# Layer-1 key squares moved from GpSimd to ScalarE, with the norm matmuls on TensorE reordered

A Trainium2 kernel in raw Bass, reviewed for correctness before it was run.

## The reference

~~~python
import numpy as np
import jax
import jax.numpy as jnp
def _softmax(x, axis=-1):
    return jax.nn.softmax(x, axis=axis)
def _gelu(x):
    return jax.nn.gelu(x, approximate=True)
def _silu(x):
    return jax.nn.silu(x)
def _sigmoid(x):
    return jax.nn.sigmoid(x)
def _layernorm(x, axis=-1, eps=1e-05):
    m = jnp.mean(x, axis=axis, keepdims=True)
    v = jnp.var(x, axis=axis, keepdims=True)
    return (x - m) / jnp.sqrt(v + eps)
def _scatter_add(tgt, idx, src, axis=0):
    return tgt.at[idx].add(src)
def _segment_sum(src, seg, n):
    return jax.ops.segment_sum(src, seg, n)
kernel_name = 'mk_flamingo_gated_d2_seqx_r4_555cb6'
def setup_inputs(seed: int=0):
    np.random.seed(seed)
    _w = jnp.asarray
    def _rec_inputs():
        import jax
        import jax.numpy as jnp
        _rk = jax.random.key(seed)
        x = 7.22e-05 + 1 * jax.random.normal(jax.random.fold_in(_rk, 1), (1, 2048, 256), jnp.float32)
        _lenS = 2048 - jax.random.randint(jax.random.fold_in(_rk, 7), (1,), 0, max(1, 2048 // 4) + 1, jnp.int32)
        _lenS2 = 1601 - jax.random.randint(jax.random.fold_in(_rk, 8), (1,), 0, max(1, 1601 // 4) + 1, jnp.int32)
        _ctx_768P = jax.random.normal(jax.random.fold_in(_rk, 11), (1, 16, 192), jnp.float32)
        _ctx_768c = jax.random.dirichlet(jax.random.fold_in(_rk, 511), 0.3 * jnp.ones((16,), jnp.float32), (1, 1601))
        _ctx_768t = jnp.einsum('bsk,bkd->bsd', _ctx_768c, _ctx_768P)
        _ctx_768t = _ctx_768t * jax.lax.rsqrt(jnp.mean(jnp.square(_ctx_768t)) + 1e-12) * 0.953939
        ctx_768 = -0.000191848 + 0.999787 * (_ctx_768t + 0.3 * jax.random.normal(jax.random.fold_in(_rk, 611), (1, 1601, 192), jnp.float32))
        _g = jax.random.normal(jax.random.fold_in(_rk, 9001), (2, 2), jnp.float32)
        _g = jnp.sign(_g) * jnp.maximum(jnp.abs(_g), 1.0) + (_g == 0) * 1.0
        g_xattn = _g[0]
        g_ffn = _g[1]
        return (x, ctx_768, g_xattn, g_ffn)
    x, ctx_768, g_xattn, g_ffn = _rec_inputs()
    def _L0_xattn_setup():
        import jax, jax.numpy as jnp
        import numpy as np
        N_HEADS = 16
        key = jax.random.key(seed)
        ks = jax.random.split(key, 8)
        b, l, m = (8, 256, 256)
        d_embed, d_cross = (256, 192)
        s_q = 1.0 / np.sqrt(d_embed)
        s_kv = 1.0 / np.sqrt(d_cross)
        return {'x': jax.random.normal(ks[0], (b, l, d_embed), jnp.float32), 'y': jax.random.normal(ks[1], (b, m, d_cross), jnp.float32), 'Wq': jax.random.normal(ks[2], (d_embed, d_embed), jnp.float32) * s_q, 'bq': jax.random.normal(ks[3], (d_embed,), jnp.float32) * 0.01, 'Wkv': jax.random.normal(ks[4], (2 * d_embed, d_cross), jnp.float32) * s_kv, 'bkv': jax.random.normal(ks[5], (2 * d_embed,), jnp.float32) * 0.01, 'Wo': jax.random.normal(ks[6], (d_embed, d_embed), jnp.float32) * s_q, 'bo': jax.random.normal(ks[7], (d_embed,), jnp.float32) * 0.01}
    _L0_xattn_all = _L0_xattn_setup()
    _L0_xattn_in = {k: v for k, v in _L0_xattn_all.items() if k in ('Wq', 'bq', 'Wkv', 'bkv', 'Wo', 'bo')}
    del _L0_xattn_all
    def _L0_ffn_setup():
        import jax, jax.numpy as jnp
        import numpy as np
        B, S, H, F, E = (1, 512, 256, 512, 8)
        def _swiglu(x, wg, wu, wd):
            return jax.nn.silu(x @ wg.T) * (x @ wu.T) @ wd.T
        key = jax.random.key(seed)
        ks = jax.random.split(key, 8)
        sc = 1.0 / np.sqrt(H)
        scf = 1.0 / np.sqrt(F)
        return {'hidden_states': jax.random.normal(ks[0], (B, S, H), jnp.float32), 'gate_w': jax.random.normal(ks[1], (E, H), jnp.float32) * sc, 'shared_gate': jax.random.normal(ks[2], (F, H), jnp.float32) * sc, 'shared_up': jax.random.normal(ks[3], (F, H), jnp.float32) * sc, 'shared_down': jax.random.normal(ks[4], (H, F), jnp.float32) * scf, 'r_gate': jax.random.normal(ks[5], (E, F, H), jnp.float32) * sc, 'r_up': jax.random.normal(ks[6], (E, F, H), jnp.float32) * sc, 'r_down': jax.random.normal(ks[7], (E, H, F), jnp.float32) * scf}
    _L0_ffn_all = _L0_ffn_setup()
    _L0_ffn_in = {k: v for k, v in _L0_ffn_all.items() if k in ('gate_w', 'shared_gate', 'shared_up', 'shared_down', 'r_gate', 'r_up', 'r_down')}
    del _L0_ffn_all
    def _L1_xattn_setup():
        import jax, jax.numpy as jnp
        import numpy as np
        IMAGE_DIM = 256
        TEXT_DIM = 192
        NUM_HEADS = 16
        HEAD_DIM = IMAGE_DIM // NUM_HEADS
        key = jax.random.key(seed)
        ks = jax.random.split(key, 14)
        B, N, M = (4, 1024, 128)
        s_img = 1.0 / np.sqrt(IMAGE_DIM)
        s_txt = 1.0 / np.sqrt(TEXT_DIM)
        s_ff = 1.0 / np.sqrt(2 * IMAGE_DIM)
        return {'x': jax.random.normal(ks[0], (B, N, IMAGE_DIM), jnp.float32), 'y': jax.random.normal(ks[1], (B, M, TEXT_DIM), jnp.float32), 'Wq': jax.random.normal(ks[2], (IMAGE_DIM, IMAGE_DIM), jnp.float32) * s_img, 'bq': jax.random.normal(ks[3], (IMAGE_DIM,), jnp.float32) * s_img, 'Wk': jax.random.normal(ks[4], (TEXT_DIM, IMAGE_DIM), jnp.float32) * s_txt, 'bk': jax.random.normal(ks[5], (IMAGE_DIM,), jnp.float32) * s_txt, 'Wv': jax.random.normal(ks[6], (TEXT_DIM, IMAGE_DIM), jnp.float32) * s_txt, 'bv': jax.random.normal(ks[7], (IMAGE_DIM,), jnp.float32) * s_txt, 'W1': jax.random.normal(ks[8], (IMAGE_DIM, 2 * IMAGE_DIM), jnp.float32) * s_img, 'b1': jax.random.normal(ks[9], (2 * IMAGE_DIM,), jnp.float32) * s_img, 'W2': jax.random.normal(ks[10], (2 * IMAGE_DIM, IMAGE_DIM), jnp.float32) * s_ff, 'b2': jax.random.normal(ks[11], (IMAGE_DIM,), jnp.float32) * s_ff}
    _L1_xattn_all = _L1_xattn_setup()
    _L1_xattn_in = {k: v for k, v in _L1_xattn_all.items() if k in ('Wq', 'bq', 'Wk', 'bk', 'Wv', 'bv', 'W1', 'b1', 'W2', 'b2')}
    del _L1_xattn_all
    def _L1_ffn_setup():
        import jax, jax.numpy as jnp
        import numpy as np
        D_MODEL = 256
        N_EXPERTS = 8
        TOP_K = 2
        LN_EPS = 1e-05
        key = jax.random.key(seed)
        ks = jax.random.split(key, 8)
        B, S, d, E = (2, 512, D_MODEL, N_EXPERTS)
        f = 2 * d
        s_in = 0.02
        return {'x': jax.random.normal(ks[0], (B, S, d), jnp.float32), 'Wg': jax.random.normal(ks[1], (d, E), jnp.float32) * s_in, 'bg': jnp.zeros((E,), jnp.float32), 'W1': jax.random.normal(ks[2], (E, d, f), jnp.float32) * s_in, 'b1': jnp.zeros((E, f), jnp.float32), 'W2': jax.random.normal(ks[3], (E, f, d), jnp.float32) * s_in, 'b2': jnp.zeros((E, d), jnp.float32), 'gamma': jnp.ones((d,), jnp.float32), 'beta': jnp.zeros((d,), jnp.float32)}
    _L1_ffn_all = _L1_ffn_setup()
    _L1_ffn_in = {k: v for k, v in _L1_ffn_all.items() if k in ('Wg', 'bg', 'W1', 'b1', 'W2', 'b2', 'gamma', 'beta')}
    del _L1_ffn_all
    return {'x': x, 'ctx_768': ctx_768, 'g_xattn': g_xattn, 'g_ffn': g_ffn, 'L0_xattn_Wq': _L0_xattn_in['Wq'], 'L0_xattn_bq': _L0_xattn_in['bq'], 'L0_xattn_Wkv': _L0_xattn_in['Wkv'], 'L0_xattn_bkv': _L0_xattn_in['bkv'], 'L0_xattn_Wo': _L0_xattn_in['Wo'], 'L0_xattn_bo': _L0_xattn_in['bo'], 'L0_ffn_gate_w': _L0_ffn_in['gate_w'], 'L0_ffn_shared_gate': _L0_ffn_in['shared_gate'], 'L0_ffn_shared_up': _L0_ffn_in['shared_up'], 'L0_ffn_shared_down': _L0_ffn_in['shared_down'], 'L0_ffn_r_gate': _L0_ffn_in['r_gate'], 'L0_ffn_r_up': _L0_ffn_in['r_up'], 'L0_ffn_r_down': _L0_ffn_in['r_down'], 'L1_xattn_Wq': _L1_xattn_in['Wq'], 'L1_xattn_bq': _L1_xattn_in['bq'], 'L1_xattn_Wk': _L1_xattn_in['Wk'], 'L1_xattn_bk': _L1_xattn_in['bk'], 'L1_xattn_Wv': _L1_xattn_in['Wv'], 'L1_xattn_bv': _L1_xattn_in['bv'], 'L1_xattn_W1': _L1_xattn_in['W1'], 'L1_xattn_b1': _L1_xattn_in['b1'], 'L1_xattn_W2': _L1_xattn_in['W2'], 'L1_xattn_b2': _L1_xattn_in['b2'], 'L1_ffn_Wg': _L1_ffn_in['Wg'], 'L1_ffn_bg': _L1_ffn_in['bg'], 'L1_ffn_W1': _L1_ffn_in['W1'], 'L1_ffn_b1': _L1_ffn_in['b1'], 'L1_ffn_W2': _L1_ffn_in['W2'], 'L1_ffn_b2': _L1_ffn_in['b2'], 'L1_ffn_gamma': _L1_ffn_in['gamma'], 'L1_ffn_beta': _L1_ffn_in['beta']}
def reference(x, ctx_768, g_xattn, g_ffn, L0_xattn_Wq, L0_xattn_bq, L0_xattn_Wkv, L0_xattn_bkv, L0_xattn_Wo, L0_xattn_bo, L0_ffn_gate_w, L0_ffn_shared_gate, L0_ffn_shared_up, L0_ffn_shared_down, L0_ffn_r_gate, L0_ffn_r_up, L0_ffn_r_down, L1_xattn_Wq, L1_xattn_bq, L1_xattn_Wk, L1_xattn_bk, L1_xattn_Wv, L1_xattn_bv, L1_xattn_W1, L1_xattn_b1, L1_xattn_W2, L1_xattn_b2, L1_ffn_Wg, L1_ffn_bg, L1_ffn_W1, L1_ffn_b1, L1_ffn_W2, L1_ffn_b2, L1_ffn_gamma, L1_ffn_beta):
    import jax
    import jax.numpy as jnp
    def _L0_xattn_ref(x, y, Wq, bq, Wkv, bkv, Wo, bo):
        import jax, jax.numpy as jnp
        import numpy as np
        N_HEADS = 16
        b, l, d = x.shape
        m = y.shape[1]
        h = N_HEADS
        dh = d // h
        q = (jnp.einsum('bld,ed->ble', x, Wq) + bq).reshape(b, l, h, dh)
        kv = (jnp.einsum('bmc,ec->bme', y, Wkv) + bkv).reshape(b, m, h, 2 * dh)
        k, v = (kv[..., :dh], kv[..., dh:])
        scale = 1.0 / jnp.sqrt(jnp.asarray(dh, x.dtype))
        att = jax.nn.softmax(jnp.einsum('blhd,bmhd->blmh', q, k) * scale, axis=2)
        out = jnp.einsum('blmh,bmhd->blhd', att, v).reshape(b, l, d)
        return jnp.einsum('bld,ed->ble', out, Wo) + bo
    def _L0_ffn_ref(hidden_states, gate_w, shared_gate, shared_up, shared_down, r_gate, r_up, r_down):
        import jax, jax.numpy as jnp
        import numpy as np
        B, S, H, F, E = (1, 512, 256, 512, 8)
        def _swiglu(x, wg, wu, wd):
            return jax.nn.silu(x @ wg.T) * (x @ wu.T) @ wd.T
        b, s, h = hidden_states.shape
        x = hidden_states.reshape(-1, h)
        shared_out = _swiglu(x, shared_gate, shared_up, shared_down)
        logits = x @ gate_w.T
        top_id = jnp.argmax(logits, axis=-1)
        score = jax.nn.sigmoid(jnp.max(logits, axis=-1))
        xs = x * score[:, None]
        def body(acc, ws):
            wg, wu, wd, e = ws
            xe = jnp.where((top_id == e)[:, None], xs, 0.0)
            return (acc + _swiglu(xe, wg, wu, wd), None)
        acc0 = jnp.zeros_like(x)
        routed_out, _ = jax.lax.scan(body, acc0, (r_gate, r_up, r_down, jnp.arange(E)))
        return (shared_out + routed_out).reshape(b, s, h)
    def _L1_xattn_ref(x, y, Wq, bq, Wk, bk, Wv, bv, W1, b1, W2, b2):
        import jax, jax.numpy as jnp
        import numpy as np
        IMAGE_DIM = 256
        TEXT_DIM = 192
        NUM_HEADS = 16
        HEAD_DIM = IMAGE_DIM // NUM_HEADS
        B, N, _ = x.shape
        M = y.shape[1]
        q = (x @ Wq + bq).reshape(B, N, NUM_HEADS, HEAD_DIM)
        k = (y @ Wk + bk).reshape(B, M, NUM_HEADS, HEAD_DIM)
        v = (y @ Wv + bv).reshape(B, M, NUM_HEADS, HEAD_DIM)
        scale = 1.0 / np.sqrt(HEAD_DIM)
        scores = jnp.einsum('bnhd,bmhd->bhnm', q, k) * scale
        attn = jax.nn.softmax(scores, axis=-1)
        out = jnp.einsum('bhnm,bmhd->bnhd', attn, v).reshape(B, N, IMAGE_DIM)
        h = jax.nn.relu(out @ W1 + b1)
        return h @ W2 + b2
    def _L1_ffn_ref(x, Wg, bg, W1, b1, W2, b2, gamma, beta):
        import jax, jax.numpy as jnp
        import numpy as np
        D_MODEL = 256
        N_EXPERTS = 8
        TOP_K = 2
        LN_EPS = 1e-05
        logits = jnp.einsum('bsd,de->bse', x, Wg) + bg
        topk_vals, topk_idx = jax.lax.top_k(logits, TOP_K)
        topk_w = jax.nn.softmax(topk_vals, axis=-1)
        h = jax.nn.relu(jnp.einsum('bsd,edf->bsef', x, W1) + b1)
        eo = jnp.einsum('bsef,efd->bsed', h, W2) + b2
        sel = jnp.take_along_axis(eo, topk_idx[..., None], axis=2)
        mixed = jnp.sum(sel * topk_w[..., None], axis=2)
        y = mixed + x
        mu = jnp.mean(y, axis=-1, keepdims=True)
        var = jnp.mean(jnp.square(y - mu), axis=-1, keepdims=True)
        return gamma * (y - mu) * jax.lax.rsqrt(var + LN_EPS) + beta
    x = x + jnp.tanh(g_xattn[0]) * _L0_xattn_ref(_layernorm(x, axis=-1), ctx_768, L0_xattn_Wq, L0_xattn_bq, L0_xattn_Wkv, L0_xattn_bkv, L0_xattn_Wo, L0_xattn_bo)
    x = x + jnp.tanh(g_ffn[0]) * _L0_ffn_ref(_layernorm(x, axis=-1), L0_ffn_gate_w, L0_ffn_shared_gate, L0_ffn_shared_up, L0_ffn_shared_down, L0_ffn_r_gate, L0_ffn_r_up, L0_ffn_r_down)
    x = x + jnp.tanh(g_xattn[1]) * _L1_xattn_ref(_layernorm(x, axis=-1), ctx_768, L1_xattn_Wq, L1_xattn_bq, L1_xattn_Wk, L1_xattn_bk, L1_xattn_Wv, L1_xattn_bv, L1_xattn_W1, L1_xattn_b1, L1_xattn_W2, L1_xattn_b2)
    x = x + jnp.tanh(g_ffn[1]) * _L1_ffn_ref(_layernorm(x, axis=-1), L1_ffn_Wg, L1_ffn_bg, L1_ffn_W1, L1_ffn_b1, L1_ffn_W2, L1_ffn_b2, L1_ffn_gamma, L1_ffn_beta)
    return x
_drawn_inputs = setup_inputs
def setup_inputs(seed=0):
    import zlib
    import numpy as np
    out = dict(_drawn_inputs(seed))
    spreads = {'g_ffn': (-1.0, 0.2),
     'L1_ffn_bg': (0.0, 0.1),
     'L1_ffn_b1': (0.0, 0.1),
     'L1_ffn_b2': (0.0, 0.1),
     'L1_ffn_gamma': (1.0, 0.2),
     'L1_ffn_beta': (0.0, 0.1)}
    factors = {'L0_xattn_bq': 5.741, 'L0_xattn_bo': 2.877, 'L1_xattn_bq': 4.734, 'L1_xattn_bk': 8.0}
    for name, (base, spread) in spreads.items():
        noise = np.random.default_rng([zlib.crc32(name.encode()), seed]).standard_normal(out[name].shape)
        drawn = base * np.exp(spread * noise) if base else spread * noise
        out[name] = jnp.asarray(drawn.astype(out[name].dtype))
    for name, factor in factors.items():
        out[name] = (out[name] * factor).astype(out[name].dtype)
    return out
~~~

## The kernel before

This version passed the check below.

Parts that the change does not touch are left out, as marked.

~~~python
from contextlib import ExitStack
import concourse.bass as bass
from concourse import mybir
F32 = mybir.dt.float32
BF16 = mybir.dt.bfloat16
I32 = mybir.dt.int32
U32 = mybir.dt.uint32
ALU = mybir.AluOpType
ACT = mybir.ActivationFunctionType
AX = mybir.AxisListType
P = 128
S, D = 2048, 256
M, C = 1601, 192
H, DH = 16, 16
F, E = 512, 8
EPS = 1e-5
SCALE = 1.0 / DH ** 0.5
NT = S // P
KD = D // P
NC = -(-M // P)
MP = NC * P
CH = C // 2
QB = 512
NB = S // QB
TB = QB // P
HG = 4
NG = H // HG
KB = MP // 4
KLAST = M - 3 * KB
VW = 32
ROWS = 6 * DH
SHIFT = 3
STEPS = NG * NC * 2
SB = 3
KC = KB // 4
MW = (M - 1) // 4 + 1
SAFE = 40.0
KSLOT = [0, 1, 2, 0, 1, 0]
QSLOT = [0, 1, 2, 1, 2, 2]
RUNS = [(0, 0, 0, 3), (3, 0, 1, 2), (5, 0, 2, 1)]
NL = 2 * (S // P) // 4
# ... lines 42 to 51 left out
def build(nc, a, out, stage=99):
    ctx = ExitStack()
    with ctx:
        def sb(name, shape, dt=F32):
            return ctx.enter_context(nc.sbuf_tensor(name, shape, dt))
        layers = [Layer(0), Layer(1)]
        k_img = [nc.dram_tensor(f"k_img{l}", [3, DH, H, MP], BF16).ap() for l in range(2)]
        q_img = [nc.dram_tensor(f"q_img{l}", [3, DH, H, S], BF16).ap() for l in range(2)]
        shift_dram = [nc.dram_tensor(f"shift{l}", [SHIFT, H, S], BF16).ap() for l in range(2)]
        list_x = [nc.dram_tensor(f"list_x{l.n}", [(l.tiles + 1) * P, D], F32).ap() for l in layers]
        list_y = [nc.dram_tensor(f"list_y{l.n}", [l.tiles * P, D], F32).ap() for l in layers]
# ... lines 63 to 162 left out
        for i in range(2):
            for j in range(3):
                part1[i][j], at = view(work, at, [KD, KB], BF16)
        full1, rest1 = [None] * 2, None
        full1[0], at = view(work, at, [KD, KB])
        full1[1], _ = view(work, 0, [KD, KB])
        rest1, _ = view(work, KD * QB, [KD, KB])
        squares1, _ = view(arena, (E + 1) * (2 * KD * F + 4 * D), [KD, KB], BF16)
        TS = 2 * NT
        lg = sb("lg", [P, NT, E])
# ... lines 173 to 188 left out
        ps = ctx.enter_context(nc.psum_tensor("ps", [P, 8, 512], F32))
        sems = {}
        def sem(name):
            if name not in sems:
                sems[name] = nc.alloc_semaphore(name)
# ... lines 194 to 208 left out
        def keep(name):
            if name not in kept:
                kept[name] = nc.alloc_semaphore(name)
# ... lines 212 to 221 left out
        def load_wv(eng, l):
            for k in range(2):
                eng.dma_start(wv[0:CH, k, :], a[f"wv{l}"][k * CH:(k + 1) * CH, :]).then_inc(s_wv[l], 16)
            eng.dma_start(wv[CH:CH + 1, 1, :], a[f"bv{l}"].rearrange("(a n) -> a n", a=1)).then_inc(s_wv[l], 16)
        def project_k(l, ko, n, bank):
            for ki in range(2):
                last = nc.tensor.matmul(ps[:, bank, 0:KB], wk[0:CH + ki, ki, ko * P:(ko + 1) * P],
                                        ctxT[0:CH + ki, ki, n * KB:(n + 1) * KB], start=(ki == 0), stop=(ki == 1))
            return last
        def norm_sums(out, sq, c):
# ... lines 232 to 259 left out
        def pad_v(chain):
            chain(nc.gpsimd.memset(v_aug[:, :, :, DH:VW], 0.0))
            chain(nc.gpsimd.memset(v_aug[:, 0:NC - 1, :, DH:DH + 1], 1.0))
            chain(nc.gpsimd.memset(v_aug[0:M - (NC - 1) * P, NC - 1, :, DH:DH + 1], 1.0))
        def ones_row(pool, n=1):
            nc.gpsimd.memset(k2[ROWS:ROWS + SHIFT, 0, :], 0.0).then_inc(s_kones, 1)
            pool.wait_ge(s_kones, 2 * n - 1)
            nc.gpsimd.memset(k2[ROWS:ROWS + SHIFT, 0, 0:M], 1.0).then_inc(s_kones, 1)
            pool.wait_ge(s_kones, 2 * n)
        def spread_ones(eng, done, n=1):
            eng.wait_ge(s_kones, 2 * n)
            eng.dma_start(k2[ROWS:ROWS + SHIFT, 1:H, :],
                          k2[ROWS:ROWS + SHIFT, 0:1, :].broadcast_to([SHIFT, H - 1, MP])).then_inc(done, 16)
        def consts_dve():
# ... lines 274 to 278 left out
            for l in range(2):
                nc.vector.memset(norms[l][:, :], 0.0).then_inc(s_set, 1)
        def consts_pool(pool):
            chain = Chain(pool, "const_chain")
            chain(nc.gpsimd.memset(ident[:, :], 0.0))
            nc.gpsimd.affine_select(out=ident[:, :], in_=ident[:, :], compare_op=ALU.not_equal, fill=1.0,
                                    base=0, pattern=[[-1, P]], channel_multiplier=1).then_inc(s_id, 1)
            chain(nc.gpsimd.memset(below[:, :], 0.0))
            nc.gpsimd.affine_select(out=below[:, :], in_=below[:, :], compare_op=ALU.is_ge, fill=1.0,
                                    base=0, pattern=[[-1, P]], channel_multiplier=1)
            nc.gpsimd.iota(iota8[:, :], pattern=[[1, E]], base=0, channel_multiplier=0,
                           allow_small_or_imprecise_dtypes=True)
            nc.gpsimd.iota(iota_tile[:, :], pattern=[[P, 48]], base=0, channel_multiplier=0,
                           allow_small_or_imprecise_dtypes=True)
        def norm_rows(step, src, dst, n=TB):
# ... lines 294 to 299 left out
            step(nc.vector.tensor_scalar(var_e[:, 0:n], mv[:, 0:n, 1], EPS, None, ALU.add))
            nc.vector.tensor_scalar(var_h[:, 0:n], var_e[:, 0:n], -0.5, None, ALU.mult)
            step(nc.vector.tensor_scalar(half_bits[:, 0:n], var_e[:, 0:n].bitcast(I32), 1, None,
                                         ALU.logical_shift_right))
            step(nc.vector.tensor_scalar(root_bits[:, 0:n], half_bits[:, 0:n], -1.0, float(0x5F3759DF), ALU.mult,
                                         ALU.add))
            for _ in range(4):
                step(nc.vector.tensor_tensor(newton[:, 0:n], rstd[:, 0:n], rstd[:, 0:n], ALU.mult))
                step(nc.vector.tensor_tensor(newton[:, 0:n], newton[:, 0:n], var_h[:, 0:n], ALU.mult))
                step(nc.vector.scalar_tensor_tensor(out=rstd[:, 0:n], in0=newton[:, 0:n], scalar=1.5,
                                                    in1=rstd[:, 0:n], op0=ALU.add, op1=ALU.mult))
            for t in range(n):
                last = nc.vector.tensor_scalar(dst(t), src(t), mv[:, t, 0:1], rstd[:, t:t + 1], ALU.subtract,
                                               ALU.mult)
            return last
        def attention(L):
# ... lines 316 to 328 left out
            items += [("q", b) for b in range(NB)]
            width = lambda n: KB if items[n][0] == "k" else QB
            def load_q2(eng, at, g, done=None):
                cols = bass.ds(at, QB)
# ... lines 333 to 339 left out
            with nc.Block() as block:
                @block.sync
                def _(sp):
# ... lines 343 to 348 left out
                    if l == 0:
# ... lines 350 to 354 left out
                        load_wk(sp, 0)
                        for i, cols in enumerate([slice(0, 2 * KB), slice(2 * KB, M)]):
                            for k in range(2):
                                sp.dma_start(ctxT[0:CH, k, cols], a["ctxT"][k * CH:(k + 1) * CH, cols]
# ... lines 359 to 455 left out
                def _(pe):
# ... lines 457 to 465 left out
                    def item(n):
# ... lines 467 to 469 left out
                        else:
                            pe.wait_ge(s_xtc, b + 1)
                        for ko in range(KD):
                            if n >= 2:
                                pe.wait_ge(s_hi, KD * (n - 2) + ko + 1)
                            bank = 4 + 2 * (n % 2) + ko
                            if kind == "k":
                                last = project_k(0, ko, b, bank)
                            else:
                                for ki in range(KD):
                                    last = nc.tensor.matmul(ps[:, bank, :], wq[:, ki, ko * P:(ko + 1) * P],
                                                            xnT[b % 2][:, ki, :], start=(ki == 0), stop=(ki == KD - 1))
                            last.then_inc(s_pr, 1)
# ... lines 483 to 539 left out
                def _(dve):
# ... lines 541 to 585 left out
                    chain(nc.vector.tensor_reduce(tops[0:1, 0:2], ps[0:1, 4, 0:2 * P].rearrange("p (a b) -> p a b", a=2),
                                                  AX.X, ALU.max))
                    chain(nc.vector.tensor_tensor(tops[0:1, 2:3], tops[0:1, 0:1], tops[0:1, 1:2], ALU.mult))
                    chain(nc.vector.tensor_scalar(unsafe[0:1, :], tops[0:1, 2:3], SAFE * SAFE, None, ALU.is_gt))
                @block.gpsimd
                def _(pool):
                    if l == 0:
                        ones_row(pool)
                        consts_pool(pool)
                    for n in range(len(items)):
                        if n >= 2:
                            pool.wait_ge(s_nrm, n - 1)
                        pool.wait_ge(s_full, KD * (n + 1))
                        nc.gpsimd.tensor_tensor(squares[:, n % 2, :, 0:width(n)], full[n % 2][:, :, 0:width(n)],
                                                full[n % 2][:, :, 0:width(n)], ALU.mult).then_inc(s_sq, 1)
                        if l == 0 and n == 0:
                            pad_v(Chain(pool, "v_pad_chain"))
            s_hq, s_ms, s_mm, s_mt, s_mc, s_mo, s_md = (
                sem(f"head_q{l}"), sem(f"max_scores{l}"), sem(f"max_taken{l}"), sem(f"max_turned{l}"),
# ... lines 605 to 696 left out
            NU = 2 + (4 if L.mlp else 0)
            def use(b, k):
                return (b - 1) * NU + k + 1
            with nc.Block() as block:
                @block.tensor
                def _(pe):
                    def scores(b, w):
                        g, c = divmod(w, NC)
                        if c == 0:
                            pe.wait_ge(s_q2[g], (b + 1) * 16 * 4)
                            if isinstance(b, int) and b == 0:
                                keys_in(pe, [g])
                        for half in range(2):
                            u = 2 * w + half
                            buf = 2 * (u % SB)
                            last_read = u - SB if u >= SB else max(v for v in range(STEPS) if v % SB == u % SB) - STEPS
                            if not (isinstance(b, int) and b == 0 and u < SB):
                                pe.wait_ge(s_exp, b * STEPS + last_read + 1)
                            for j in range(2):
# ... lines 716 to 719 left out
                    def weigh(b, w):
                        g, c = divmod(w, NC)
                        pe.wait_ge(s_exp, b * STEPS + 2 * w + 2)
                        peeled = isinstance(b, int) and b == 0
                        if c == 0 and not (peeled and g < 2):
                            pe.wait_ge(s_u, b * NG + g - 1)
                            if g == 1:
# ... lines 727 to 754 left out
                    def tail(b, w):
                        k = 4 if L.mlp else 0
                        if L.mlp and 5 <= w < 9:
                            hidden(b - 1, w - 5, use(b, w - 5))
                        elif 9 <= w < 13:
# ... lines 760 to 777 left out
                def _(act):
                    def body(b, first):
                        for u in range(STEPS):
                            w, half = divmod(u, 2)
                            buf = 2 * (u % SB)
                            act.wait_ge(s_qk, b * STEPS + u + 1)
                            if half == 0 and not (first and w < 2):
                                act.wait_ge(s_pv, b * NG * NC + w - 1)
                            nc.scalar.activation(probs[:, w % 2, 2 * half:2 * half + 2, :], ps[:, buf:buf + 2, :],
# ... lines 787 to 791 left out
                def _(dve):
                    tg = tgate[:, l:l + 1]
                    def group(b, g):
# ... lines 795 to 801 left out
                        dve.wait_ge(s_inv, n)
                        if g >= 2 or not (isinstance(b, int) and b == 0):
                            dve.wait_ge(s_oc[g % 2], (b * (NG // 2) + g // 2) * 16 * HG)
                        nc.vector.tensor_tensor(o_norm[:, g % 2, :], pv_sb, sums, ALU.mult).then_inc(s_on, 1)
                        dve.drain()
                    def tail(b, now, first_group=None):
# ... lines 808 to 815 left out
                        for pair in range(2):
# ... lines 817 to 822 left out
                            nc.vector.scalar_tensor_tensor(out=rows, in0=y_tmp.rearrange("p (t d) -> p t d", d=D),
                                                           scalar=tg, in1=rows, op0=ALU.mult,
                                                           op1=ALU.add).then_inc(s_xup[pair], 1)
                            dve.wait_ge(s_xup[pair], now + 1)
# ... lines 827 to 848 left out
                def _(sp):
                    def gather_heads(b, g):
                        later = g == 0 and not (isinstance(b, int) and b == 0)
                        sp.wait_ge(s_on, b * NG + g + 1)
                        if later:
# ... lines 854 to 887 left out
        def moe(L):
            l = L.n
            NTL, T = L.tiles, L.slots
# ... lines 891 to 900 left out
                        eng.dma_start(dst[:, e, :, :], w.rearrange("(k p) n -> p k n", p=P)).then_inc(s_e[e], 16)
                else:
                    eng.dma_start(w_gate[:, e, :, :], a["ew1"][e].rearrange("(k p) n -> p k n", p=P)).then_inc(s_e[e], 16)
                    eng.dma_start(w_down[:, e, :, :], a["ew2"][e].rearrange("(k p) n -> p k n", p=P)).then_inc(s_e[e], 16)
                    eng.dma_start(eb1[:, e, :], spread(a["eb1"][e], F)).then_inc(s_e[e], 16)
                    eng.dma_start(eb2[:, e, :], spread(a["eb2"][e], D)).then_inc(s_e[e], 16)
            rxT = [view(work, i * KD * QB, [KD, QB])[0] for i in range(2)]
            s_kp, s_kf, s_kh, s_ks, s_kn = (sem(f"k1_projected{l}"), sem(f"k1_full{l}"), sem(f"k1_high{l}"),
                                            sem(f"k1_squared{l}"), sem(f"k1_summed{l}"))
            s_kr, s_km, s_kl, s_kd = (sem(f"k1_rest{l}"), sem(f"k1_mid{l}"), sem(f"k1_low{l}"),
                                      [sem(f"k1_parts_out{l}_{i}") for i in range(2)])
            with nc.Block() as block:
                @block.sync
                def _(sp):
                    sp.dma_start(rw[:, :, :], a[f"rw{l}"].rearrange("(k p) n -> p k n", p=P)).then_inc(s_w, 16)
                    if l == 1:
                        sp.dma_start(rb[:, :], spread(a["rb1"], E)).then_inc(s_w, 16)
                        sp.dma_start(gamma[:, :], spread(a["gamma"], D)).then_inc(s_w, 16)
                        sp.dma_start(beta[:, :], spread(a["beta"], D)).then_inc(s_w, 16)
                    for e in ([E] if l == 0 else []) + list(range(E)):
                        load_expert(sp, e)
                    if l == 0:
                        sp.dma_start(list_x[0][0:S, :].rearrange("(t p) d -> p t d", p=P), xn[:, :, :]
                                     ).then_inc(s_sh, 16)
                        for n in range(4):
                            sp.wait_ge(s_kl, n + 1)
                            store_parts(sp, k_img[1], part1[n % 2], slice(n * KB, (n + 1) * KB), False, s_kd[n % 2])
                        for i in range(2):
                            sp.wait_ge(s_kd[i], 96)
                    for q in s_e:
                        sp.wait_ge(q, 16 * (3 if l == 0 else 4))
                @block.tensor
                def _(pe):
                    pe.wait_ge(s_w, 16 if l == 0 else 64)
                    def logits(b):
                        pe.wait_ge(s_xtc, b + 1)
                        for t in range(TB):
                            n = b * TB + t
                            for k in range(KD):
                                last = nc.tensor.matmul(ps[:, 4, n * E:(n + 1) * E],
                                                        rxT[b % 2][:, k, t * P:(t + 1) * P], rw[:, k, :],
                                                        start=(k == 0), stop=(k == KD - 1), skip_group_check=True)
                        if b == NB - 1:
                            last.then_inc(s_lg, 1)
                    def k_item(n):
                        for ko in range(KD):
                            if n or ko:
                                pe.wait_ge(s_kh, n * KD + ko)
                            project_k(1, ko, n, 7).then_inc(s_kp, 1)
                    def k_norm(n):
                        pe.wait_ge(s_ks, n + 1)
                        norm_sums(ps[:, 3, n * 4 * H:(n + 1) * 4 * H], squares1, KC).then_inc(s_kn, 1)
                    for b in range(NB):
                        if b >= 2:
                            pe.wait_ge(s_xtc, b - 1)
                        for t in range(TB):
                            for k in range(KD):
                                last = nc.tensor.transpose(ps[:, 2 * (b % 2) + k, t * P:(t + 1) * P],
                                                           xn[:, b * TB + t, k * P:(k + 1) * P], ident[:, :])
                        last.then_inc(s_xt, 1)
                        if b:
                            logits(b - 1)
                    logits(NB - 1)
                    if l == 0:
                        k_item(0)
                    pe.wait_ge(s_oh, 1)
                    nc.tensor.matmul(ps[:, 5, 0:T * E], below[:, :], oh[:, 0:T, :], start=True, stop=True)
                    nc.tensor.matmul(ps[:, 6, 0:T * E], ones[:, :], oh[:, 0:T, :], start=True, stop=True
                                     ).then_inc(s_cnt, 1)
                    if l == 0:
                        k_norm(0)
                        for n in range(1, 4):
                            k_item(n)
                            k_norm(n)
                @block.scalar
                def _(act):
                    for b in range(NB):
                        act.wait_ge(s_xt, b + 1)
                        nc.scalar.activation(rxT[b % 2], ps[:, 2 * (b % 2):2 * (b % 2) + 2, :],
                                             ACT.Copy).then_inc(s_xtc, 1)
                    def k_item(n):
                        for ko in range(KD):
                            act.wait_ge(s_kp, n * KD + ko + 1)
                            if n == 1 and ko == 0:
                                act.wait_ge(s_lg, 1)
                            if n >= 2 and ko == 0:
                                act.wait_ge(s_kl, n - 1)
                                act.wait_ge(s_ks, n - 1)
                                act.wait_ge(s_kd[n % 2], 48)
                            nc.scalar.activation(full1[n % 2][:, ko, :], ps[:, 7, 0:KB], ACT.Copy).then_inc(s_kf, 1)
                            nc.scalar.activation(part1[n % 2][0][:, ko, :], ps[:, 7, 0:KB], ACT.Copy).then_inc(s_kh, 1)
                    if l == 0:
                        k_item(0)
                    act.wait_ge(s_mx, 1)
                    if l == 0:
                        nc.scalar.activation(wts[:, 0, :], mx[:, :, 0], ACT.Exp, scale=-1.0).then_inc(s_ex, 1)
                        for n in range(1, 4):
                            k_item(n)
                    else:
                        nc.scalar.activation(wts[:, 0, :], wts[:, 2, :], ACT.Exp).then_inc(s_ex, 1)
                @block.vector
                def _(dve):
                    chain = Chain(dve, f"route_chain{l}")
                    dve.wait_ge(s_lg, 1)
                    logit_ps = ps[:, 4, 0:NT * E].rearrange("p (t e) -> p t e", e=E)
                    if l == 0:
                        chain(nc.vector.tensor_copy(lg[:, :, :], logit_ps))
                    else:
                        chain(nc.vector.tensor_tensor(lg[:, :, :], logit_ps,
                                                      rb[:, :].unsqueeze(1).broadcast_to([P, NT, E]), ALU.add))
                    for t in range(NT):
                        last = nc.vector.max(mx[:, t, :], lg[:, t, :])
                    chain(last)
                    for t in range(NT):
                        last = nc.vector.max_index(ix[:, t, :], mx[:, t, :], lg[:, t, :])
                    chain(last)
                    if l == 1:
                        chain(nc.vector.tensor_tensor(wts[:, 2, :], mx[:, :, 1], mx[:, :, 0], ALU.subtract))
                    chain(nc.vector.tensor_copy(ixf[:, :, :], ix[:, :, :]))
                    for i in range(T):
                        last = nc.vector.tensor_scalar(oh[:, i, :], iota8[:, :], ixf[:, i % NT, i // NT:i // NT + 1],
                                                       None, ALU.is_equal)
                        if i == 0:
                            last.then_inc(s_mx, 1)
                    last.then_inc(s_oh, 1)
                    dve.wait_ge(s_ex, 1)
                    chain(nc.vector.tensor_scalar(wts[:, 1, :], wts[:, 0, :], 1.0, None, ALU.add))
                    chain(nc.vector.reciprocal(wts[:, 2, :], wts[:, 1, :]))
                    if l == 1:
                        chain(nc.vector.tensor_tensor(wts[:, 1, :], wts[:, 0, :], wts[:, 2, :], ALU.mult))
                    else:
                        dve.wait_ge(s_sh, 16)
                        for t in range(NT):
                            last = nc.vector.tensor_scalar(xn[:, t, :], xn[:, t, :], wts[:, 2, t:t + 1], None, ALU.mult)
                        last.then_inc(s_xs, 1)
                    dve.wait_ge(s_cnt, 1)
                    before = ps[:, 5, 0:T * E].rearrange("p (t e) -> p t e", e=E)
                    tots = ps[:, 6, 0:T * E].rearrange("p (t e) -> p t e", e=E)
                    chain(nc.vector.tensor_copy(tot[:, 0:T, :], tots))
                    chain(nc.vector.tensor_copy(scan[0][:, 0:T, :], tots))
                    i, step = 0, 1
# ... lines 1042 to 1050 left out
                    chain(nc.vector.tensor_copy(padc[:, 0, :], padi[:, 1, :]))
                    chain(nc.vector.tensor_copy(ends[0][:, :], padc[:, 0, :]))
                    j, step = 0, 1
                    while step < E:
                        nc.vector.tensor_copy(ends[1 - j][:, 0:step], ends[j][:, 0:step])
                        chain(nc.vector.tensor_tensor(ends[1 - j][:, step:E], ends[j][:, step:E],
                                                      ends[j][:, 0:E - step], ALU.add))
                        j, step = 1 - j, 2 * step
                    end = ends[j]
                    chain(nc.vector.tensor_tensor(padc[:, 1, :], end[:, :], padc[:, 0, :], ALU.subtract))
                    chain(nc.vector.tensor_tensor(other[:, 0:T, :], incl[:, 0:T, :], tot[:, 0:T, :], ALU.subtract))
                    chain(nc.vector.tensor_tensor(incl[:, 0:T, :], before, other[:, 0:T, :], ALU.add))
                    chain(nc.vector.tensor_tensor(other[:, 0:T, :], incl[:, 0:T, :],
                                                  padc[:, 1, :].unsqueeze(1).broadcast_to([P, T, E]), ALU.add))
                    chain(nc.vector.tensor_tensor(incl[:, 0:T, :], other[:, 0:T, :], oh[:, 0:T, :], ALU.mult))
                    chain(nc.vector.tensor_reduce(slotf[:, 0:T], incl[:, 0:T, :], AX.X, ALU.add))
                    nc.vector.tensor_scalar(slot[:, 0:T], slotf[:, 0:T], float(L.shared * P), None, ALU.add
                                            ).then_inc(s_slot, 1)
                    routed = NTL - L.shared
                    chain(nc.vector.memset(tilef[:, :], float(E)))
                    tv = tilef[:, L.shared:NTL]
                    chain(nc.vector.memset(tv, 0.0))
                    for e in range(E - 1):
                        chain(nc.vector.scalar_tensor_tensor(out=tv, in0=iota_tile[:, 0:routed], scalar=end[:, e:e + 1],
                                                             in1=tv, op0=ALU.is_ge, op1=ALU.add))
                    chain(nc.vector.tensor_copy(tile_e[:, :], tilef[:, :]))
                    if l == 0:
                        for n in range(4):
                            dve.wait_ge(s_kh, KD * (n + 1))
                            nc.vector.tensor_tensor(rest1, full1[n % 2], part1[n % 2][0], ALU.subtract
                                                    ).then_inc(s_kr, 1)
                            dve.wait_ge(s_kr, n + 1)
                            nc.vector.tensor_copy(part1[n % 2][1], rest1).then_inc(s_km, 1)
                            dve.wait_ge(s_km, n + 1)
                            nc.vector.tensor_tensor(part1[n % 2][2], rest1, part1[n % 2][1], ALU.subtract
                                                    ).then_inc(s_kl, 1)
                            dve.wait_ge(s_kl, n + 1)
                        dve.wait_ge(s_kn, 4)
                        nc.vector.tensor_reduce(norms[1][0:KC, 0:4],
                                                ps[0:KC, 3, 0:4 * 4 * H].rearrange("p (n x) -> p n x", n=4),
                                                AX.X, ALU.max)
                @block.gpsimd
                def _(pool):
                    pool.wait_ge(s_slot, 1)
                    if l == 0:
                        pool.wait_ge(s_xs, 1)
                    for i in range(T):
                        nc.gpsimd.indirect_dma_start(
                            out=list_x[l], out_offset=bass.IndirectOffsetOnAxis(ap=slot[:, i:i + 1], axis=0),
                            in_=xn[:, i % NT, :], in_offset=None).then_inc(s_send, 16)
                    if l == 0:
                        for n in range(4):
                            pool.wait_ge(s_kf, KD * (n + 1))
                            if n:
                                pool.wait_ge(s_kn, n)
                            nc.gpsimd.tensor_tensor(squares1, full1[n % 2], full1[n % 2], ALU.mult).then_inc(s_ks, 1)
                    pool.wait_ge(s_send, 16 * T)
            s_ld = [sem(f"rows_in{l}_{i}") for i in range(2)]
            s_st = [sem(f"rows_out{l}_{i}") for i in range(2)]
            s_t, s_tc, s_gu, s_ga, s_h = (sem(f"tile_T{l}"), sem(f"tile_Tc{l}"), sem(f"tile_gu{l}"),
                                          sem(f"tile_act{l}"), sem(f"tile_h{l}"))
            s_ht, s_hc, s_dn, s_y = sem(f"tile_hT{l}"), sem(f"tile_hTc{l}"), sem(f"tile_down{l}"), sem(f"tile_y{l}")
            s_first = sem(f"tile_b1{l}")
            with nc.Block() as block:
                @block.sync
                def _(sp):
                    def load(i, par, first=False):
                        at = i * P if first else sp.snap(i * P)
                        if not first:
                            sp.wait_ge(s_t, i - 1)
                        sp.dma_start(rows_in[par], list_x[l][bass.ds(at, P), :]).then_inc(s_ld[par], 16)
                    def store(i, par):
                        at = i * P if isinstance(i, int) else sp.snap(i * P)
                        sp.wait_ge(s_y, i + 1)
                        sp.dma_start(list_y[l][bass.ds(at, P), :], rows_out[par]).then_inc(s_st[par], 16)
                    load(0, 0, True)
                    load(1, 1, True)
                    with sp.Fori(0, NTL // 2) as pair:
                        for par in range(2):
                            load(pair * 2 + par + 2, par)
                            store(pair * 2 + par, par)
                    store(NTL - 1, 0)
                    sp.wait_ge(s_st[0], 16 * (NTL // 2 + 1))
                    sp.wait_ge(s_st[1], 16 * (NTL // 2))
                    for i in range(2):
                        sp.wait_ge(s_ld[i], 16 * (NTL // 2 + 1))
                @block.tensor
                def _(pe):
                    def expert(i):
                        return pe.value_load(tile_e[0:1, bass.ds(i, 1)], min_val=0, max_val=L.experts - 1)
                    def turn_rows(i, par, half):
                        pe.wait_ge(s_ld[par], 16 * (half + 1))
                        for k in range(KD):
                            last = nc.tensor.transpose(ps[:, par, k * P:(k + 1) * P],
                                                       rows_in[par][:, k * P:(k + 1) * P], ident[:, :])
                        last.then_inc(s_t, 1)
                    def up(i, par):
                        e = expert(i)
                        pe.wait_ge(s_tc, i + 1)
                        for n, w in enumerate([w_gate, w_up] if l == 0 else [w_gate]):
                            for k in range(KD):
                                last = nc.tensor.matmul(ps[:, 2 + 2 * par + n, :], rowsT[par][:, k, :],
                                                        w[:, bass.ds(e, 1), k, :].rearrange("p a n -> p (a n)"),
                                                        start=(k == 0), stop=(k == KD - 1))
                        last.then_inc(s_gu, 1)
                    def turn_hidden(i, par):
# ... lines 1157 to 1205 left out
                def _(dve):
# ... lines 1207 to 1210 left out
                    def hidden(i, par):
                        if l == 0:
                            dve.wait_ge(s_ga, i + 1)
                            nc.vector.tensor_tensor(hid[par], act_g[par], ps[:, 3 + 2 * par, :], ALU.mult
                                                    ).then_inc(s_h, 1)
                        else:
# ... lines 1217 to 1260 left out
            with nc.Block() as block:
                @block.gpsimd
                def _(pool):
                    for t in range(NT):
                        for k in range(L.top):
                            i = k * NT + t
                            nc.gpsimd.indirect_dma_start(
                                out=got[k][:, t, :], out_offset=None, in_=list_y[l],
                                in_offset=bass.IndirectOffsetOnAxis(ap=slot[:, i:i + 1], axis=0)
                            ).then_inc(s_back[t // TB], 16)
                        if l == 0 and t == 0:
                            ones_row(pool, 2)
                    if l == 0:
                        pad_v(Chain(pool, "v_pad_chain1"))
                @block.tensor
                def _(pe):
# ... lines 1277 to 1304 left out
                def _(dve):
                    tg = tgate[:, 2 + l:3 + l]
                    chain = Chain(dve, f"back_chain{l}")
                    if l == 1:
                        nc.vector.tensor_scalar(gamma[:, :], gamma[:, :], tg, None, ALU.mult)
                        chain(nc.vector.tensor_scalar(beta[:, :], beta[:, :], tg, None, ALU.mult))
                    for b in range(NB):
                        ts = slice(b * TB, (b + 1) * TB)
                        dve.wait_ge(s_back[b], 16 * TB * L.top)
                        if l == 0:
                            dve.wait_ge(s_ysh[b], 16)
                            chain(nc.vector.tensor_tensor(got[0][:, ts, :], got[0][:, ts, :], got[1][:, ts, :], ALU.add))
                            chain(nc.vector.scalar_tensor_tensor(
                                out=x[:, ts, :].rearrange("p t d -> p (t d)"),
                                in0=got[0][:, ts, :].rearrange("p t d -> p (t d)"), scalar=tg,
                                in1=x[:, ts, :].rearrange("p t d -> p (t d)"), op0=ALU.mult, op1=ALU.add))
                            continue
                        for t in range(b * TB, (b + 1) * TB):
                            last = nc.vector.scalar_tensor_tensor(out=xn[:, t, :], in0=got[0][:, t, :],
                                                                  scalar=wts[:, 2, t:t + 1], in1=xn[:, t, :],
                                                                  op0=ALU.mult, op1=ALU.add)
                        chain(last)
                        for t in range(b * TB, (b + 1) * TB):
                            last = nc.vector.scalar_tensor_tensor(out=got[0][:, t, :], in0=got[1][:, t, :],
                                                                  scalar=wts[:, 1, t:t + 1], in1=xn[:, t, :],
                                                                  op0=ALU.mult, op1=ALU.add)
                        chain(last)
                        chain(norm_rows(chain, lambda t: got[0][:, b * TB + t, :], lambda t: got[0][:, b * TB + t, :]))
                        gb = gamma[:, :].unsqueeze(1).broadcast_to([P, TB, D])
                        bb = beta[:, :].unsqueeze(1).broadcast_to([P, TB, D])
                        chain(nc.vector.tensor_tensor(got[0][:, ts, :], got[0][:, ts, :], gb, ALU.mult))
                        chain(nc.vector.tensor_tensor(x[:, ts, :], x[:, ts, :], bb, ALU.add))
                        nc.vector.tensor_tensor(x[:, ts, :], x[:, ts, :], got[0][:, ts, :], ALU.add).then_inc(s_xf, 1)
# ... lines 1338 to 1345 left out
        for L in layers:
# ... lines 1347 to 1353 left out
            n += 1
            if n == stage and n < 4:
                return dump()
def layout(inputs, np):
# ... lines 1358 to 1380 left out
def kernel(**inputs):
# ... lines 1382 to 1386 left out
    aps = {k[3:]: nc.dram_tensor(k, v.shape, mybir.dt.from_np(v.dtype), kind="ExternalInput").ap()
           for k, v in arrays.items()}
    out = nc.dram_tensor("out_x", (1, S, D), F32, kind="ExternalOutput").ap()
# ... lines 1390 to 1393 left out
~~~

## The change

While layer 0's expert routing runs, the kernel also projects layer 1's keys and sums their squares for the softmax safety bound. This version squares each projected half on ScalarE, straight from PSUM bank 7, so GpSimd only has to issue the scatter DMAs. TensorE issues each norm sum one item late, after the next item's projections, so that it need not stand waiting at `k_norm`'s own `s_ks` wait. The semaphore counts are rescaled to two increments per item.

~~~diff
--- before.py
+++ after.py
@@ -947,9 +947,9 @@
                             if n or ko:
                                 pe.wait_ge(s_kh, n * KD + ko)
                             project_k(1, ko, n, 7).then_inc(s_kp, 1)
                     def k_norm(n):
-                        pe.wait_ge(s_ks, n + 1)
+                        pe.wait_ge(s_ks, KD * (n + 1))
                         norm_sums(ps[:, 3, n * 4 * H:(n + 1) * 4 * H], squares1, KC).then_inc(s_kn, 1)
                     for b in range(NB):
                         if b >= 2:
                             pe.wait_ge(s_xtc, b - 1)
@@ -967,12 +967,12 @@
                     nc.tensor.matmul(ps[:, 5, 0:T * E], below[:, :], oh[:, 0:T, :], start=True, stop=True)
                     nc.tensor.matmul(ps[:, 6, 0:T * E], ones[:, :], oh[:, 0:T, :], start=True, stop=True
                                      ).then_inc(s_cnt, 1)
                     if l == 0:
-                        k_norm(0)
                         for n in range(1, 4):
                             k_item(n)
-                            k_norm(n)
+                            k_norm(n - 1)
+                        k_norm(3)
                 @block.scalar
                 def _(act):
                     for b in range(NB):
                         act.wait_ge(s_xt, b + 1)
@@ -984,11 +984,13 @@
                             if n == 1 and ko == 0:
                                 act.wait_ge(s_lg, 1)
                             if n >= 2 and ko == 0:
                                 act.wait_ge(s_kl, n - 1)
-                                act.wait_ge(s_ks, n - 1)
                                 act.wait_ge(s_kd[n % 2], 48)
                             nc.scalar.activation(full1[n % 2][:, ko, :], ps[:, 7, 0:KB], ACT.Copy).then_inc(s_kf, 1)
+                            if n and ko == 0:
+                                act.wait_ge(s_kn, n)
+                            nc.scalar.activation(squares1[:, ko, :], ps[:, 7, 0:KB], ACT.Square).then_inc(s_ks, 1)
                             nc.scalar.activation(part1[n % 2][0][:, ko, :], ps[:, 7, 0:KB], ACT.Copy).then_inc(s_kh, 1)
                     if l == 0:
                         k_item(0)
                     act.wait_ge(s_mx, 1)
@@ -1097,14 +1099,8 @@
                     for i in range(T):
                         nc.gpsimd.indirect_dma_start(
                             out=list_x[l], out_offset=bass.IndirectOffsetOnAxis(ap=slot[:, i:i + 1], axis=0),
                             in_=xn[:, i % NT, :], in_offset=None).then_inc(s_send, 16)
-                    if l == 0:
-                        for n in range(4):
-                            pool.wait_ge(s_kf, KD * (n + 1))
-                            if n:
-                                pool.wait_ge(s_kn, n)
-                            nc.gpsimd.tensor_tensor(squares1, full1[n % 2], full1[n % 2], ALU.mult).then_inc(s_ks, 1)
                     pool.wait_ge(s_send, 16 * T)
             s_ld = [sem(f"rows_in{l}_{i}") for i in range(2)]
             s_st = [sem(f"rows_out{l}_{i}") for i in range(2)]
             s_t, s_tc, s_gu, s_ga, s_h = (sem(f"tile_T{l}"), sem(f"tile_Tc{l}"), sem(f"tile_gu{l}"),
~~~

## The check

The check is the build for the chip, then a run in the instruction-level simulator with its race detector on. The run must end, and the outputs must be finite and agree with the reference within bounds. The ways it can end:

A. it passes
B. a data race: two accesses to the same memory (SBUF, PSUM or DRAM) that nothing orders, a PSUM bank conflict among them
C. a semaphore race: a wait that different increments can meet, or an increment or clear that is not ordered with a wait and can change what the wait sees
D. deadlock or hang: instructions wait on each other for ever, whether the build finds the cycle, the simulator stops, or the run times out
E. NaN or inf turns up in an output or on the way
F. wrong values: finite, but they differ from the reference by more than the check allows
G. a read of memory that was never written or still holds another tile's data, or an access out of bounds
H. the build refuses the kernel: no space, an operand or instruction that the hardware rules do not allow, or a check of the builder such as low-precision accumulation
I. the chip stops the program with an error

## The review, before the run

The constants that matter are KD = 2, KB = 416 and four key items. Only the `l == 0` path changes, inside the first block of `moe`.

**Order of TensorE against ScalarE (highest risk).** `squares1` is a single buffer, so ScalarE must not overwrite it for item n until the norm matmuls of item n-1 have read it. The new guard is `if n and ko == 0: act.wait_ge(s_kn, n)`. It sits before the Square and before the `part1` copy that increments `s_kh`.

TensorE's order is now `k_item(0)`, the two count matmuls, `k_item(1)`, `k_norm(0)`, `k_item(2)`, and so on. Bank 7 is also a single buffer, so `k_item` waits `pe.wait_ge(s_kh, n * KD + ko)` before each projection.

Traced with numbers:
- Item 0: TensorE projects ko=0 (`s_kp`=1). ScalarE copies, squares without a guard (n=0), and copies `part1` (`s_kh`=1). TensorE projects ko=1 (`s_kp`=2), and ScalarE finishes with `s_ks`=2, `s_kh`=2.
- The `s_mx`, `s_ex`, `s_oh` and `s_cnt` exchange completes, because none of it needs later key items.
- Item 1, ko=0: TensorE needs `s_kh` >= 2, which holds, and projects (`s_kp`=3).
- Item 1, ko=1: TensorE waits for `s_kh` >= 3.
- ScalarE, item 1, ko=0: `s_kp` >= 3 and `s_lg` >= 1 hold. It writes `full1[1]`, then waits for `s_kn` >= 1.
- The first increment of `s_kn` comes from `k_norm(0)`, which TensorE issues only after both halves of `k_item(1)`.
- The third increment of `s_kh` is the `part1` copy that ScalarE issues only after its `s_kn` wait.

TensorE waits for ScalarE's `s_kh`=3 while ScalarE waits for TensorE's `s_kn`=1. Both streams are in order at these waits, and no other visible line increments either semaphore. `s_kn` is local to `moe`, under the name `k1_summed0`, and starts at zero.

The stall spreads. VectorE stops in its n=1 trip at `dve.wait_ge(s_kh, KD * (n + 1))`, needing 4. SP stops at `s_kl` >= 2. The block never ends.

The old order escaped this. GpSimd held the `s_kn` wait, so no such wait stood ahead of the `s_kh` increments in ScalarE's stream, and `k_norm(n)` came before `k_item(n + 1)`. With one `squares1` buffer and ScalarE's `s_kn` wait ahead of the `part1` copy that increments `s_kh`, `k_norm(n-1)` must precede the second projection of `k_item(n)`. Alternatively, `squares1` could have two buffers, with ScalarE's `s_kn` guard one item looser.

**Counts.** `s_ks` now rises twice per item, and `k_norm` waits for `KD * (n + 1)`, which matches. `s_kf` is still incremented but no visible wait uses it, which is harmless.

**`full1` and `part1` reuse.** Dropping `s_ks` from the n >= 2 guard is sound. GpSimd no longer reads `full1`, and VectorE's reads are covered by `s_kl` >= n-1. The `part1` stores are covered by `s_kd[n % 2]` >= 48.

**Bank 7.** All three ScalarE reads precede the `s_kh` increment on one in-order engine, and TensorE's next write waits for that increment. No bank conflict arises.

**Bank 3.** The norm sums write it long after ScalarE's `rxT` copies have read the transposes, because the routing results come first.

**`squares1` placement.** Its offset `(E + 1) * (2 * KD * F + 4 * D)` lies just past the nine experts' weights, so the expert loads do not touch it. Its first write is now earlier in the block, but it remains inside the same block.

**Operands.** A Square from fp32 PSUM into bf16 SBUF of [128, 416] is legal on ScalarE. The PSUM page of the Trainium skill lists ScalarE as a PSUM reader. Squaring the same fp32 value and rounding to bf16 gives the old numerics, so values are not a concern.

The least trusted place is `act.wait_ge(s_kn, n)` together with `k_norm(n - 1)` placed after `k_item(n)`.

Chances: A 2%, B 2%, C 1%, D 93%, E 0.5%, F 0.5%, G 0.5%, H 0.5%, I 0%.

Forecast: D.

## The result

The version deadlocked.

~~~text
DeadlockException: Deadlock detected!
simulate(): machine quiescent with 48 timeline(s) still parked — deadlock:
  core 0 I-4042: parked on SemWait { wait: SyncWait { sync_type: semaphore, id: 149, ant_name: Some("k1_low0"), wait_mode: sem_ge_imm, wait_value: Some(2), wait_reg: None }, receive_overhead_ns: 0 }
  core 0 I-4149: parked on DeviceAcquire { device: Engine { engine: PE, component: WAIT_STAGE }, role: OTHER, parts: DeviceParts { mask: 65535, mode: 0 } }
  core 0 I-4149: parked on SemWait { wait: SyncWait { sync_type: semaphore, id: 144, ant_name: Some("k1_high0"), wait_mode: sem_ge_imm, wait_value: Some(3), wait_reg: None }, receive_overhead_ns: 29 }
  core 0 I-4150: parked on DeviceAcquire { device: Engine { engine: PE, component: WAIT_STAGE }, role: OTHER, parts: DeviceParts { mask: 65535, mode: 0 } }
  core 0 I-4152: parked on DeviceAcquire { device: Engine { engine: PE, component: WAIT_STAGE }, role: OTHER, parts: DeviceParts { mask: 65535, mode: 0 } }
  core 0 I-4153: parked on DeviceAcquire { device: Engine { engine: PE, component: WAIT_STAGE }, role: OTHER, parts: DeviceParts { mask: 65535, mode: 0 } }
  core 0 I-4154: parked on DeviceAcquire { device: Engine { engine: PE, component: WAIT_STAGE }, role: OTHER, parts: DeviceParts { mask: 65535, mode: 0 } }
  core 0 I-4155: parked on DeviceAcquire { device: Engine { engine: PE, component: WAIT_STAGE }, role: OTHER, parts: DeviceParts { mask: 65535, mode: 0 } }
  core 0 I-4156: parked on DeviceAcquire { device: Engine { engine: PE, component: WAIT_STAGE }, role: OTHER, parts: DeviceParts { mask: 65535, mode: 0 } }
  core 0 I-4157: parked on DeviceAcquire { device: Engine { engine: PE, component: WAIT_STAGE }, role: OTHER, parts: DeviceParts { mask: 65535, mode: 0 } }
  core 0 I-4164: parked on DeviceAcquire { device: Engine { engine: PE, component: ISSUE_QUEUE }, role: OTHER, parts: DeviceParts { mask: 65535, mode: 0 } }
  core 0 I-4223: parked on SemWait { wait: SyncWait { sync_type: semaphore, id: 146, ant_name: Some("k1_summed0"), wait_mode: sem_ge_imm, wait_value: Some(1), wait_reg: None }, receive_overhead_ns: 8 }
  core 0 I-4224: parked on DeviceAcquire { device: Engine { engine: Activation, component: WAIT_STAG
~~~

## The repair

A later version passed the same check. Against the failing version:

~~~diff
--- before.py
+++ after.py
@@ -963,20 +963,20 @@
                     logits(NB - 1)
                     if l == 0:
                         k_item(0)
                     pe.wait_ge(s_oh, 1)
                     nc.tensor.matmul(ps[:, 5, 0:T * E], below[:, :], oh[:, 0:T, :], start=True, stop=True)
                     nc.tensor.matmul(ps[:, 6, 0:T * E], ones[:, :], oh[:, 0:T, :], start=True, stop=True
                                      ).then_inc(s_cnt, 1)
                     if l == 0:
                         for n in range(1, 4):
+                            k_norm(n - 1)
                             k_item(n)
-                            k_norm(n - 1)
                         k_norm(3)
                 @block.scalar
                 def _(act):
                     for b in range(NB):
                         act.wait_ge(s_xt, b + 1)
                         nc.scalar.activation(rxT[b % 2], ps[:, 2 * (b % 2):2 * (b % 2) + 2, :],
                                              ACT.Copy).then_inc(s_xtc, 1)
                     def k_item(n):
                         for ko in range(KD):
~~~

## Why

**The fault.** Two in-order streams each hold back the increment the other needs. The lines are in the `l == 0` path of `moe`.

TensorE, in code order:
- `k_item(1)` runs first. Before its ko=1 projection it executes `pe.wait_ge(s_kh, n * KD + ko)`, which is `s_kh` >= 1·2 + 1 = 3.
- `k_norm(n - 1)` with n=1, that is `k_norm(0)`, stands after the whole of `k_item(1)`. The only visible increment of `s_kn` is in `k_norm`, on `norm_sums(...).then_inc(s_kn, 1)`, so this call gives the first one.

ScalarE, in code order, for item 1 at ko=0:
- It copies `full1`.
- It then executes `act.wait_ge(s_kn, n)`, which is `s_kn` >= 1.
- Only after that come the Square and the `part1` copy with `.then_inc(s_kh, 1)`.

**Order of events.** Item 0 passes, because the guard `if n and ko == 0` is off. It leaves `s_kh` = 2, `s_ks` = 2 and `s_kn` = 0. TensorE projects item 1, ko=0, and stops for the third `s_kh`. ScalarE takes that projection and stops for the first `s_kn`. The third `s_kh` lies behind ScalarE's wait, and the first `s_kn` lies behind TensorE's wait.

**The tool text.**
- I-4149 is parked on `k1_high0` with value 3. Only n=1, ko=1 gives n·KD + ko = 3.
- I-4223 is parked on `k1_summed0` with value 1. Only item 1 gives that value.
- I-4042 is parked on `k1_low0` with value 2. The code gives SP's wait that value in its n=1 trip, `sp.wait_ge(s_kl, n + 1)`; VectorE's and ScalarE's waits for the same value stand behind waits that are not yet met. VectorE must produce it, and its n=1 trip needs `s_kh` >= 4. SP is therefore a follower and not part of the cycle.

The listing is cut off in the Activation lines, so VectorE's own parked wait is not printed.

**The repair.** It moves one line: `k_norm(n - 1)` now stands before `k_item(n)`. TensorE's sequence becomes item 0, norm 0, item 1, norm 1 and so on to norm 3. That is exactly the sequence of the version before the change.

The waits are now well founded. `k_norm(n - 1)` needs `s_ks` >= 2n, from ScalarE's squares of item n-1. Of the norms, those squares need no more than `s_kn` >= n-1, which the preceding norm gives. When ScalarE reaches item n, the `s_kn` >= n it asks for comes from a norm that no longer depends on any `s_kh` of item n. The cycle is removed, not hidden. No wait was weakened, and the single `squares1` buffer stays protected.

Every line of the repair concerns the fault. The rest of the change stays in the version that passed: the Square on ScalarE, the doubled `s_ks` count, the removed GpSimd loop and the dropped `s_ks` guard. With the old TensorE order, these and ScalarE's `s_kn` guard pass together.

**What was given up.** TensorE again issues the norm of item n-1 before it projects item n. One way to keep the late norm would be a second `squares1` buffer and a guard one item looser (not run). The evidence gives no timing for any of these versions.

## On a chip

The same two waits would block each other on a chip, since the increment each engine waits for stands behind the other engine's own wait in an in-order instruction stream, so the run would hang until the runtime's timeout. This rests on the code and on the Trainium skill's page on debugging hangs, which names an unsatisfiable set of semaphore waits as a cause of kernel hangs; it was not run on a chip.

## The review in hindsight

The review was right, in letter and in cause. The deciding step was to write out both streams for item 1 with numbers. It placed ScalarE's `s_kn` >= 1 wait ahead of the third `s_kh` increment, and TensorE's `s_kh` >= 3 wait ahead of the first `s_kn` increment. The tool printed those two values, and also the `s_kl` >= 2 that the review gave for SP.

Its first remedy, that `k_norm(n-1)` must come before the second projection of `k_item(n)`, is met by the repair, which puts it before both projections. The explanation of why the old order escaped also holds: GpSimd held the `s_kn` wait, so no such wait stood ahead of the `s_kh` increments in ScalarE's stream. The review did not remark that the old TensorE order with the new ScalarE squares would be enough; the repair is just that. Its statement about VectorE follows from the code, but the cut listing does not show it.

## What to carry to other kernels

When work moves from one engine to another, the waits it still needs move with it, and every increment later in the new engine's stream then depends on them. List those increments and check that none is needed, directly or through another engine, before the awaited one can be issued. When a consumer is moved one item later, count the buffers it frees: with a single buffer the producer of item n needs the consumer of item n-1 finished, so that consumer may not stand behind a wait for an increment that item n's producer issues after its own wait for the buffer.
